# Final combine of the routed experts: order of the row gathers and the semaphores that hand them to the vector engine

A Trainium2 kernel in raw Bass, reviewed for correctness before it was run.

## The reference

~~~python
import numpy as np
import jax
import jax.numpy as jnp
def _softmax(x, axis=-1):
    return jax.nn.softmax(x, axis=axis)
def _gelu(x):
    return jax.nn.gelu(x, approximate=True)
def _silu(x):
    return jax.nn.silu(x)
def _sigmoid(x):
    return jax.nn.sigmoid(x)
def _layernorm(x, axis=-1, eps=1e-05):
    m = jnp.mean(x, axis=axis, keepdims=True)
    v = jnp.var(x, axis=axis, keepdims=True)
    return (x - m) / jnp.sqrt(v + eps)
def _scatter_add(tgt, idx, src, axis=0):
    return tgt.at[idx].add(src)
def _segment_sum(src, seg, n):
    return jax.ops.segment_sum(src, seg, n)
kernel_name = 'mk_decoder_preln_d1_seqx_r8_a13c59'
def setup_inputs(seed: int=0):
    np.random.seed(seed)
    _w = jnp.asarray
    def _rec_inputs():
        import jax
        import jax.numpy as jnp
        _rk = jax.random.key(seed)
        x = -0.000125 + 0.9999 * jax.random.normal(jax.random.fold_in(_rk, 1), (4, 256, 256), jnp.float32)
        _lenS = 256 - jax.random.randint(jax.random.fold_in(_rk, 7), (4,), 0, max(1, 256 // 4) + 1, jnp.int32)
        _lenS2 = 256 - jax.random.randint(jax.random.fold_in(_rk, 8), (4,), 0, max(1, 256 // 4) + 1, jnp.int32)
        itok_BxS_13_99985 = jax.random.randint(jax.random.fold_in(_rk, 11), (4, 256), 13, 99986, jnp.int32)
        _ctx_2048P = jax.random.normal(jax.random.fold_in(_rk, 12), (4, 16, 256), jnp.float32)
        _ctx_2048c = jax.random.dirichlet(jax.random.fold_in(_rk, 512), 0.3 * jnp.ones((16,), jnp.float32), (4, 256))
        _ctx_2048t = jnp.einsum('bsk,bkd->bsd', _ctx_2048c, _ctx_2048P)
        _ctx_2048t = _ctx_2048t * jax.lax.rsqrt(jnp.mean(jnp.square(_ctx_2048t)) + 1e-12) * 0.953939
        ctx_2048 = 6.82029e-06 + 0.0200006 * (_ctx_2048t + 0.3 * jax.random.normal(jax.random.fold_in(_rk, 612), (4, 256, 256), jnp.float32))
        return (x, itok_BxS_13_99985, ctx_2048)
    x, itok_BxS_13_99985, ctx_2048 = _rec_inputs()
    def _L0_attn_setup():
        import jax, jax.numpy as jnp
        import numpy as np
        BLOCK = 32
        NUM_HEADS = 16
        HEAD_DIM = 128
        FP4_GRID = jnp.array([0.0, 0.5, 1.0, 1.5, 2.0, 3.0, 4.0, 6.0], dtype=jnp.float32)
        def quantize_to_mxfp4(w, block_size=BLOCK):
            D, F = w.shape
            blocks = w.reshape(D // block_size, block_size, F)
            amax = jnp.max(jnp.abs(blocks), axis=1)
            e = jnp.floor(jnp.log2(jnp.maximum(amax, 1e-12) / 6.0))
            scale = jnp.exp2(e)
            v = blocks / scale[:, None, :]
            idx = jnp.argmin(jnp.abs(jnp.abs(v)[..., None] - FP4_GRID), axis=-1)
            codes = jnp.sign(v) * FP4_GRID[idx]
            return (codes.reshape(D, F).astype(jnp.float32), scale.astype(jnp.float32))
        def _mxfp4_matmul(x, codes, scales, block_size=BLOCK):
            w = codes * jnp.repeat(scales, block_size, axis=0)
            return x @ w
        key = jax.random.key(seed)
        ks = jax.random.split(key, 9)
        B, S, D = (2, 256, 256)
        feat = NUM_HEADS * HEAD_DIM
        x = jax.random.normal(ks[0], (B, S, D), dtype=jnp.float32)
        def make_w(k, din, dout):
            w = jax.random.normal(k, (din, dout), dtype=jnp.float32) * (1.0 / np.sqrt(din))
            return quantize_to_mxfp4(w, BLOCK)
        wq_codes, wq_scales = make_w(ks[1], D, feat)
        wk_codes, wk_scales = make_w(ks[2], D, feat)
        wv_codes, wv_scales = make_w(ks[3], D, feat)
        wo_codes, wo_scales = make_w(ks[4], feat, D)
        bq = jnp.zeros((feat,), jnp.float32)
        bk = jnp.zeros((feat,), jnp.float32)
        bv = jnp.zeros((feat,), jnp.float32)
        bo = jnp.zeros((D,), jnp.float32)
        return {'x': x, 'wq_codes': wq_codes, 'wq_scales': wq_scales, 'bq': bq, 'wk_codes': wk_codes, 'wk_scales': wk_scales, 'bk': bk, 'wv_codes': wv_codes, 'wv_scales': wv_scales, 'bv': bv, 'wo_codes': wo_codes, 'wo_scales': wo_scales, 'bo': bo}
    _L0_attn_all = _L0_attn_setup()
    _L0_attn_in = {k: v for k, v in _L0_attn_all.items() if k in ('wq_codes', 'wq_scales', 'bq', 'wk_codes', 'wk_scales', 'bk', 'wv_codes', 'wv_scales', 'bv', 'wo_codes', 'wo_scales', 'bo')}
    del _L0_attn_all
    def _L0_xattn_setup():
        import jax, jax.numpy as jnp
        import numpy as np
        B, S, D = (4, 512, 256)
        E = 4
        F = 1024 // E
        VOCAB = 12500
        key = jax.random.key(seed)
        k1, k2, k3, k4, k5 = jax.random.split(key, 5)
        hidden_states = jax.random.normal(k1, (B, S, D), dtype=jnp.float32)
        token_ids = jax.random.randint(k2, (B, S), 0, VOCAB, dtype=jnp.int64)
        Wg = jax.random.normal(k3, (E, F, D), dtype=jnp.float32) * 0.02
        Wu = jax.random.normal(k4, (E, F, D), dtype=jnp.float32) * 0.02
        Wd = jax.random.normal(k5, (E, D, F), dtype=jnp.float32) * 0.02
        return {'hidden_states': hidden_states, 'token_ids': token_ids, 'Wg': Wg, 'Wu': Wu, 'Wd': Wd}
    _L0_xattn_all = _L0_xattn_setup()
    _L0_xattn_in = {k: v for k, v in _L0_xattn_all.items() if k in ()}
    del _L0_xattn_all
    def _L0_ffn_setup():
        import jax, jax.numpy as jnp
        import numpy as np
        E = 32
        K = 4
        H = 256
        I = 128
        RSF = 1.0
        B, S = (2, 128)
        def _mlp(x, wg, wu, wd):
            return jax.nn.silu(x @ wg) * (x @ wu) @ wd
        key = jax.random.key(seed)
        ks = jax.random.split(key, 9)
        sc = 0.02
        return {'x': jax.random.normal(ks[0], (B, S, H), jnp.float32), 'router_w': jax.random.normal(ks[1], (E, H), jnp.float32) * sc, 'bias': jnp.zeros((E,), jnp.float32), 'w_gate': jax.random.normal(ks[2], (E, H, I), jnp.float32) * sc, 'w_up': jax.random.normal(ks[3], (E, H, I), jnp.float32) * sc, 'w_down': jax.random.normal(ks[4], (E, I, H), jnp.float32) * sc, 'sw_gate': jax.random.normal(ks[5], (H, I), jnp.float32) * sc, 'sw_up': jax.random.normal(ks[6], (H, I), jnp.float32) * sc, 'sw_down': jax.random.normal(ks[7], (I, H), jnp.float32) * sc}
    _L0_ffn_all = _L0_ffn_setup()
    _L0_ffn_in = {k: v for k, v in _L0_ffn_all.items() if k in ('router_w', 'bias', 'w_gate', 'w_up', 'w_down', 'sw_gate', 'sw_up', 'sw_down')}
    del _L0_ffn_all
    return {'x': x, 'itok_BxS_13_99985': itok_BxS_13_99985, 'ctx_2048': ctx_2048, 'L0_attn_wq_codes': _L0_attn_in['wq_codes'], 'L0_attn_wq_scales': _L0_attn_in['wq_scales'], 'L0_attn_bq': _L0_attn_in['bq'], 'L0_attn_wk_codes': _L0_attn_in['wk_codes'], 'L0_attn_wk_scales': _L0_attn_in['wk_scales'], 'L0_attn_bk': _L0_attn_in['bk'], 'L0_attn_wv_codes': _L0_attn_in['wv_codes'], 'L0_attn_wv_scales': _L0_attn_in['wv_scales'], 'L0_attn_bv': _L0_attn_in['bv'], 'L0_attn_wo_codes': _L0_attn_in['wo_codes'], 'L0_attn_wo_scales': _L0_attn_in['wo_scales'], 'L0_attn_bo': _L0_attn_in['bo'], 'L0_ffn_router_w': _L0_ffn_in['router_w'], 'L0_ffn_bias': _L0_ffn_in['bias'], 'L0_ffn_w_gate': _L0_ffn_in['w_gate'], 'L0_ffn_w_up': _L0_ffn_in['w_up'], 'L0_ffn_w_down': _L0_ffn_in['w_down'], 'L0_ffn_sw_gate': _L0_ffn_in['sw_gate'], 'L0_ffn_sw_up': _L0_ffn_in['sw_up'], 'L0_ffn_sw_down': _L0_ffn_in['sw_down']}
def reference(x, itok_BxS_13_99985, ctx_2048, L0_attn_wq_codes, L0_attn_wq_scales, L0_attn_bq, L0_attn_wk_codes, L0_attn_wk_scales, L0_attn_bk, L0_attn_wv_codes, L0_attn_wv_scales, L0_attn_bv, L0_attn_wo_codes, L0_attn_wo_scales, L0_attn_bo, L0_ffn_router_w, L0_ffn_bias, L0_ffn_w_gate, L0_ffn_w_up, L0_ffn_w_down, L0_ffn_sw_gate, L0_ffn_sw_up, L0_ffn_sw_down):
    import jax
    import jax.numpy as jnp
    def _L0_attn_ref(x, wq_codes, wq_scales, bq, wk_codes, wk_scales, bk, wv_codes, wv_scales, bv, wo_codes, wo_scales, bo):
        import jax, jax.numpy as jnp
        import numpy as np
        BLOCK = 32
        NUM_HEADS = 16
        HEAD_DIM = 128
        FP4_GRID = jnp.array([0.0, 0.5, 1.0, 1.5, 2.0, 3.0, 4.0, 6.0], dtype=jnp.float32)
        def quantize_to_mxfp4(w, block_size=BLOCK):
            D, F = w.shape
            blocks = w.reshape(D // block_size, block_size, F)
            amax = jnp.max(jnp.abs(blocks), axis=1)
            e = jnp.floor(jnp.log2(jnp.maximum(amax, 1e-12) / 6.0))
            scale = jnp.exp2(e)
            v = blocks / scale[:, None, :]
            idx = jnp.argmin(jnp.abs(jnp.abs(v)[..., None] - FP4_GRID), axis=-1)
            codes = jnp.sign(v) * FP4_GRID[idx]
            return (codes.reshape(D, F).astype(jnp.float32), scale.astype(jnp.float32))
        def _mxfp4_matmul(x, codes, scales, block_size=BLOCK):
            w = codes * jnp.repeat(scales, block_size, axis=0)
            return x @ w
        B, S, D = x.shape
        q = _mxfp4_matmul(x, wq_codes, wq_scales) + bq
        k = _mxfp4_matmul(x, wk_codes, wk_scales) + bk
        v = _mxfp4_matmul(x, wv_codes, wv_scales) + bv
        q = q.reshape(B, S, NUM_HEADS, HEAD_DIM)
        k = k.reshape(B, S, NUM_HEADS, HEAD_DIM)
        v = v.reshape(B, S, NUM_HEADS, HEAD_DIM)
        scores = jnp.einsum('bqhd,bkhd->bhqk', q, k) / jnp.sqrt(jnp.float32(HEAD_DIM))
        attn = jax.nn.softmax(scores, axis=-1)
        out = jnp.einsum('bhqk,bkhd->bqhd', attn, v).reshape(B, S, NUM_HEADS * HEAD_DIM)
        return _mxfp4_matmul(out, wo_codes, wo_scales) + bo
    def _L0_xattn_ref(hidden_states, token_ids, Wg, Wu, Wd):
        import jax, jax.numpy as jnp
        import numpy as np
        B, S, D = (4, 512, 256)
        E = 4
        F = 1024 // E
        VOCAB = 12500
        tokens_per_expert = VOCAB // E
        tid = jnp.clip(token_ids, 0, VOCAB - 1)
        expert_ids = jnp.minimum(tid // tokens_per_expert, E - 1)
        out = jnp.zeros_like(hidden_states)
        for e in range(E):
            g = jax.nn.silu(jnp.einsum('bsd,fd->bsf', hidden_states, Wg[e]))
            u = jnp.einsum('bsd,fd->bsf', hidden_states, Wu[e])
            y = jnp.einsum('bsf,df->bsd', g * u, Wd[e])
            out = jnp.where((expert_ids == e)[..., None], y, out)
        return out
    def _L0_ffn_ref(x, router_w, bias, w_gate, w_up, w_down, sw_gate, sw_up, sw_down):
        import jax, jax.numpy as jnp
        import numpy as np
        E = 32
        K = 4
        H = 256
        I = 128
        RSF = 1.0
        B, S = (2, 128)
        def _mlp(x, wg, wu, wd):
            return jax.nn.silu(x @ wg) * (x @ wu) @ wd
        b, s, h = x.shape
        xs = x.reshape(-1, h)
        T = xs.shape[0]
        logits = xs @ router_w.T
        scores = jax.nn.sigmoid(logits)
        _, idx = jax.lax.top_k(scores + bias[None, :], K)
        w = jnp.take_along_axis(scores, idx, axis=1)
        w = w / (w.sum(-1, keepdims=True) + 1e-20) * RSF
        combine = jnp.zeros((T, E), scores.dtype).at[jnp.arange(T)[:, None], idx].add(w)
        def body(acc, ws):
            wg, wu, wd, c = ws
            return (acc + _mlp(xs, wg, wu, wd) * c[:, None], None)
        out, _ = jax.lax.scan(body, jnp.zeros_like(xs), (w_gate, w_up, w_down, combine.T))
        out = out + _mlp(xs, sw_gate, sw_up, sw_down)
        return out.reshape(b, s, h)
    x = x + _L0_attn_ref(_layernorm(x, axis=-1), L0_attn_wq_codes, L0_attn_wq_scales, L0_attn_bq, L0_attn_wk_codes, L0_attn_wk_scales, L0_attn_bk, L0_attn_wv_codes, L0_attn_wv_scales, L0_attn_bv, L0_attn_wo_codes, L0_attn_wo_scales, L0_attn_bo)
    x = x + _L0_xattn_ref(_layernorm(x, axis=-1), itok_BxS_13_99985, ctx_2048, ctx_2048, ctx_2048)
    x = x + _L0_ffn_ref(_layernorm(x, axis=-1), L0_ffn_router_w, L0_ffn_bias, L0_ffn_w_gate, L0_ffn_w_up, L0_ffn_w_down, L0_ffn_sw_gate, L0_ffn_sw_up, L0_ffn_sw_down)
    return x
_drawn_inputs = setup_inputs
def setup_inputs(seed=0):
    import zlib
    import numpy as np
    out = dict(_drawn_inputs(seed))
    spreads = {'L0_attn_bq': (0.0, 0.8),
     'L0_attn_bk': (0.0, 0.8),
     'L0_attn_bv': (0.0, 0.1),
     'L0_attn_bo': (0.0, 0.1),
     'L0_ffn_bias': (0.0, 0.8)}
    factors = {'L0_attn_wq_scales': 3.339,
     'L0_attn_wk_scales': 3.339,
     'L0_attn_wv_scales': 3.007,
     'L0_ffn_router_w': 8.0,
     'L0_ffn_w_gate': 8.0,
     'L0_ffn_w_up': 8.0,
     'L0_ffn_w_down': 8.0,
     'L0_ffn_sw_gate': 4.89,
     'L0_ffn_sw_up': 4.783,
     'L0_ffn_sw_down': 4.812}
    for name, (base, spread) in spreads.items():
        noise = np.random.default_rng([zlib.crc32(name.encode()), seed]).standard_normal(out[name].shape)
        drawn = base * np.exp(spread * noise) if base else spread * noise
        out[name] = jnp.asarray(drawn.astype(out[name].dtype))
    for name, factor in factors.items():
        out[name] = (out[name] * factor).astype(out[name].dtype)
    return out
~~~

## The kernel before

This version passed the check below.

Parts that the change does not touch are left out, as marked.

~~~python
from contextlib import ExitStack
import concourse.bass as bass
from concourse import mybir
F32 = mybir.dt.float32
F32R = mybir.dt.float32r
F16 = mybir.dt.float16
BF16 = mybir.dt.bfloat16
U32 = mybir.dt.uint32
I32 = mybir.dt.int32
ALU = mybir.AluOpType
ACT = mybir.ActivationFunctionType
AX = mybir.AxisListType
P = 128
T = 1024
D = 256
NT = T // P
KT = D // P
B, S = 4, 256
H, HD = 16, 128
FEAT = H * HD
QB = 32
G = H // 2
PAIRS = 2 * B
SCALE = float(HD) ** -0.5
EPS = 1e-5
NROUTE = 4
VOCAB = 12500
HALF = 512
NH = T // HALF
NE, TOPK, FI = 32, 4, 128
SLOTS = 128
TILES = (T * TOPK + NE * (SLOTS - 1)) // SLOTS + 1
STEPS = 8
TRIPS = TILES // STEPS
LAST = 3
PACK = 4
assert TRIPS * STEPS == TILES == 64 and STEPS == 2 * PACK
CH = TOPK * NT
EW = 3 * D
Q, K, V, W = 0, 1, 2, 3
# ... lines 41 to 61 left out
PREP_SLOTS = {1: H0, 5: VC, 6: H1, 7: WC}
TURN, ATTEND = 2, 3
DRAIN = ATTEND
PRO_TILES = [("next", Q, 0, 0), ("next", K, 0, 0), ("next", Q, 0, 1), ("next", K, 0, 1)]
class Plan:
    def __init__(self, g):
# ... lines 68 to 73 left out
        start = 4 + 16 * g
        for i, slot in enumerate(self.slots):
            for place, t in enumerate(slot):
                if t is not None:
                    self.tiles.append((i, t, start + n, n, place))
# ... lines 79 to 83 left out
    def of_slot(self, i, place):
        if i < 0:
            return [] if self.first else [(("prev", K, 0, 1), None, 1, False)]
        return [(t, number, pos, s >= PAIRS) for s, t, number, pos, at in self.tiles if s == i and at == place]
    def pair(self, i):
        return self.g * PAIRS + i
    def qk_count(self, t):
# ... lines 91 to 129 left out
def decoder_layer(nc, a, out):
    ctx = ExitStack()
    with ctx:
        def sb(name, shape, dt=F32):
            return ctx.enter_context(nc.sbuf_tensor(name, shape, dt))
        def sem(name):
            return ctx.enter_context(nc.semaphore(name))
        bank = [ctx.enter_context(nc.psum_tensor(f"bank{n}", [P, HALF], F32)) for n in range(8)]
        bS, bP, bO, bJ = bank[0:2], bank[2:4], bank[4:6], bank[6:8]
        Z_BANKS = bank[2:6]
        ENDS = [bank[0:2], bank[6:8]]
# ... lines 141 to 175 left out
        pT_lo = sb("pT_lo", [P, 2, 2, S], F32R)
        yg = [nc.alloc_sbuf_tensor_at(f"yg{n}", [P, 2, NT, D], F32, offset=at) for n, at in enumerate(yg_at)]
        rmax = sb("rmax", [P, 2, 2])
        nmax = sb("nmax", [P, 2, 2])
# ... lines 180 to 213 left out
        topi = later("topi", [P, NT, 8], U32)
        chosen = later("chosen", [P, TOPK, NT], F16)
        many_at = cursor[0]
        iota_e = later("iota_e", [P, NE, CH], F16)
        iota_s = later("iota_s", [P, SLOTS, CH], F16)
        iota_tc = later("iota_tc", [P, TILES, CH], F16)
        tok_id = later("tok_id", [P, TILES, CH], F16)
        hot = later("hot", [P, NE, TOPK, NT], F16)
        two = later("two", [P, NE, 2, NT], F16)
        work = later("work", [P, NE, TOPK, NT])
        member = later("member", [P, NT, NE], BF16)
        count = later("count", [NE, 1])
# ... lines 226 to 234 left out
        place = later("place", [P, NE, NT])
        slot_f = later("slot_f", [P, TOPK, NT])
        slot_i = later("slot_i", [P, TOPK, NT], I32)
        part_i = later("part_i", [P, 2, CH], I32)
        part_h = later("part_h", [P, 2, CH], F16)
        gain = later("gain", [P, TOPK, NT])
        gsum = later("gsum", [P, NT])
        source = later("source", [P, TILES], I32)
# ... lines 243 to 250 left out
        xg_last = [nc.alloc_sbuf_tensor_at(f"xg_last{n}", [P, STEPS, D], F32, offset=at)
                   for n, at in enumerate((xg_at, one_hot_at, one_hot_at + STEPS * D * 4))]
        assert LAST == len(xg_last) and one_hot_at + 2 * STEPS * D * 4 <= arena_end
        gact = x_in[:, :, :].rearrange("p (a t) d -> p a (t d)", a=4)
        gm = prob[:, :, :, :].rearrange("p a q k -> p a (q k)")
        gu_hi = pT_hi[:, :, :, :].rearrange("p a q k -> p a (q k)")
        gu_lo = pT_lo[:, :, :, :].rearrange("p a q k -> p a (q k)")
        zeros = sb("zeros", [1, P], BF16)
        d_x = [sem(f"d_x{half}") for half in range(2)]
        d_b, d_bo, d_ids, d_cw = sem("d_b"), sem("d_bo"), sem("d_ids"), sem("d_cw")
        d_w = [sem(f"d_w{c}") for c in range(4)]
        d_out = sem("d_out")
        p_const = sem("p_const")
        p_mask = sem("p_mask")
        p_many = sem("p_many")
        p_wm = sem("p_wm")
        a_wh = sem("a_wh")
        p_wl = sem("p_wl")
        v_ln = sem("v_ln")
        a_sd = sem("a_sd")
        t_ln, a_ln, v_lnlo = sem("t_ln"), sem("a_ln"), sem("v_lnlo")
        t_b, v_b = sem("t_b"), sem("v_b")
        t_sc = sem("t_sc")
        v_m1, v_max = sem("v_m1"), sem("v_max")
        a_exp = sem("a_exp")
        v_ri, v_p = sem("v_ri"), sem("v_p")
        t_pT, a_pT, v_pT = sem("t_pT"), sem("a_pT"), sem("v_pT")
        t_o, a_o, v_o = sem("t_o"), sem("a_o"), sem("v_o")
        t_j = sem("t_j")
        a_qk, v_qk = sem("a_qk"), sem("v_qk")
        a_v, v_v = sem("a_v"), sem("v_v")
        v_w = sem("v_w")
        a_c, v_c = sem("a_c"), sem("v_c")
        t_z, a_z = sem("t_z"), sem("a_z")
        p_gm, v_t = sem("p_gm"), sem("v_t")
        a_g, v_g = sem("a_g"), sem("v_g")
        t_y, v_y = sem("t_y"), sem("v_y")
        d_r, d_sw, d_h = sem("d_r"), sem("d_sw"), sem("d_h")
        d_m = sem("d_m")
        t_rw, v_rw = sem("t_rw"), sem("v_rw")
        a_hf, v_hf = sem("a_hf"), sem("v_hf")
        t_r, a_r, v_r = sem("t_r"), sem("a_r"), sem("v_r")
        t_gu, a_s, v_h = sem("t_gu"), sem("a_s"), sem("v_h")
        t_hT, a_hT, t_dn = sem("t_hT"), sem("a_hT"), sem("t_dn")
        v_sh, a_y = sem("v_sh"), sem("a_y")
        t_x, v_x = sem("t_x"), sem("v_x")
        d_g = [sem(f"d_g{u}") for u in range(STEPS)]
        d_y = [sem(f"d_y{u}") for u in range(STEPS)]
        d_spare = sem("d_spare")
        d_gl = [sem(f"d_gl{n}") for n in range(LAST * STEPS)]
        d_yg = [sem(f"d_yg{t}") for t in range(NT)]
        v_own = sem("v_own")
        p_src, v_cmb = sem("p_src"), sem("v_cmb")
        bX, bG, bH, bY = bank[0:2], bank[2:4], bank[4:6], bank[6:8]
        SH = NT
        h_dram = nc.dram_tensor("h_dram", (T, D), F32, kind="Internal").ap()
        y_dram = nc.dram_tensor("y_dram", (TILES * SLOTS, D), F32, kind="Internal").ap()
        x_rows = a["x"].rearrange("b s d -> (b s) d").rearrange("(t p) d -> p t d", p=P)
        out_rows = out.rearrange("b s d -> (b s) d").rearrange("(t p) d -> p t d", p=P)
        codes = [a[f"w{n}_codes"].rearrange("(t p) n -> p t n", p=P) for n in "qkv"]
        scales = [a[f"w{n}_scales"] for n in "qkv"]
        wo_codes = a["wo_codes"].rearrange("(h p) n -> p h n", p=P)
        def load_chunk(eng, c, g, parts=(Q, K)):
            def spread(rows):
                return rows.unsqueeze(1).to_broadcast([rows.shape[0], QB, rows.shape[1]])
            if c in (H0, H1):
                col = g * (2 * HD) + (0 if c == H0 else HD)
                for m in parts:
                    j = (Q, K).index(m)
                    eng.dma_start(st_c[c][:, KT * j:KT * j + KT, :], codes[m][:, :, bass.ds(col, HD)]).then_inc(d_w[c], 16)
                    for kt in range(KT):
                        eng.dma_start(st_s[c][:, KT * j + kt, :],
                                      spread(scales[m][kt * 4:kt * 4 + 4, bass.ds(col, HD)])).then_inc(d_w[c], 16)
            elif c == VC:
                col = g * (2 * HD)
                dst_c = st_c[c][:, :, :].rearrange("p (t n) e -> p t (n e)", t=KT)
                dst_s = st_s[c][:, :, :].rearrange("p (t n) e -> p t (n e)", t=KT)
                eng.dma_start(dst_c, codes[V][:, :, bass.ds(col, 2 * HD)]).then_inc(d_w[c], 16)
                for kt in range(KT):
                    eng.dma_start(dst_s[:, kt, :],
                                  spread(scales[V][kt * 4:kt * 4 + 4, bass.ds(col, 2 * HD)])).then_inc(d_w[c], 16)
            else:
                dst_c = st_c[c][:, :, :].rearrange("p (h n) e -> p h (n e)", h=2)
                dst_s = st_s[c][:, :, :].rearrange("p (h n) e -> p h (n e)", h=2)
                eng.dma_start(dst_c, wo_codes[:, bass.ds(g * 2, 2), :]).then_inc(d_w[c], 16)
                for hp in range(2):
                    eng.dma_start(dst_s[:, hp, :],
                                  spread(a["wo_scales"][bass.ds(g * 8 + hp * 4, 4), :])).then_inc(d_w[c], 16)
        DMAS = {H0: 6, VC: 3, H1: 6, WC: 3}
        HT = NT // 2
        LN_STEPS = 2 * HT + 1 + 5 + HT
        R_MEMBER, R_TILES, R_PAST, R_HOT, R_EXPERT, R_SOURCE = 1, 2, 3, 4, 5, 6
        BEHIND = 3
        RSTEPS = 2 * NROUTE * KT
        def routed(n):
            return n // (NROUTE * KT), n // KT % NROUTE, n % KT
        block = ctx.enter_context(nc.Block())
        @block.sync
        def _(sp):
            def load_x(eng, half):
                ts = slice(half * HT, (half + 1) * HT)
                eng.dma_start(x_in[:, ts, :], x_rows[:, ts, :]).then_inc(d_x[half], 16)
            load_x(sp, 0)
            load_chunk(sp, H0, 0, (Q,))
            load_x(sp, 1)
            load_chunk(sp, H1, 0)
            load_chunk(sp, VC, 0)
            sp.dma_start(cw[:, :, :, :], a["ctx"].rearrange("e (t p) d -> p e t d", p=P)).then_inc(d_cw, 16)
            load_chunk(sp, WC, 0)
            sp.dma_start(bo_b[:, :], a["bo"].unsqueeze(0).to_broadcast([P, D])).then_inc(d_bo, 16)
            sp.dma_start(ids[:, :], a["tok"].rearrange("b s -> (b s)").unsqueeze(0).to_broadcast([P, T])).then_inc(d_ids, 16)
            sp.dma_start(rw_rows[:, :], a["router_w"]).then_inc(d_r, 16)
            sp.dma_start(rb[:, :], a["bias"].unsqueeze(0).to_broadcast([P, NE])).then_inc(d_r, 16)
            sp.dma_start(sgu[:, :, 0, :], a["sw_gate"].rearrange("(t p) i -> p t i", p=P)).then_inc(d_sw, 16)
            sp.dma_start(sgu[:, :, 1, :], a["sw_up"].rearrange("(t p) i -> p t i", p=P)).then_inc(d_sw, 16)
            sp.dma_start(sdn[:, :], a["sw_down"]).then_inc(d_sw, 16)
            for c, n in ((H0, 1), (H1, 2), (VC, 3)):
                sp.wait_ge(p_wl, n)
                load_chunk(sp, c, 1)
            def reload(g, chunks):
                for c in chunks:
                    sp.wait_ge(p_wl, g * 4 + 3 + {H0: 1, VC: 2, H1: 3, WC: 4}[c])
                    load_chunk(sp, c, g + (1 if c == WC else 2))
            reload(0, (H0, VC, H1, WC))
            with sp.Fori(1, G - 2) as g:
                reload(g, (H0, VC, H1, WC))
            reload(G - 2, (WC,))
            spare = y_dram[T * TOPK:TILES * SLOTS, :].rearrange("(n r) d -> n r d", r=T)
            for n in range(TILES * SLOTS // T - TOPK):
                sp.dma_start(spare[n], a["x"].rearrange("b s d -> (b s) d")).then_inc(d_spare, 16)
            sp.wait_ge(v_w, 4 * G + 1)
            EB = NE // 4
            for q in range(4):
                es = slice(q * EB, (q + 1) * EB)
                gate = a["w_gate"][es, :, :].rearrange("e (t p) i -> p e t i", p=P)
                up = a["w_up"][es, :, :].rearrange("e (t p) i -> p e t i", p=P)
                down = a["w_down"][es, :, :].rearrange("e p d -> p e d")
                gu = moe_w[:, es, 0:2 * D].rearrange("p e (t m) -> p e t m", t=KT)
                for t in range(KT):
# ... lines 390 to 392 left out
            for half in range(2):
                ts = slice(half * HT, (half + 1) * HT)
                sp.wait_ge(v_ln, (4 + half + 1) * LN_STEPS)
                sp.dma_start(h_dram.rearrange("(t p) d -> p t d", p=P)[:, ts, :], h_row[:, ts, :]).then_inc(d_h, 16)
            sp.wait_ge(d_spare, 16 * (TILES * SLOTS // T - TOPK))
            for u in range(STEPS):
                sp.sem_inc(d_y[u], 16)
            def store(it):
                for u in range(STEPS):
                    sp.wait_ge(a_y, it * STEPS + u + 1)
                    sp.dma_start(y_dram[bass.ds((it * STEPS + u) * SLOTS, SLOTS), :], ysb[:, u, :]).then_inc(d_y[u], 16)
            with sp.Fori(0, TRIPS) as it:
                store(it)
            for t in range(0, NT, 2):
                sp.wait_ge(v_cmb, (t + 2) * TOPK)
                sp.dma_start(out_rows[:, t:t + 2, :], x_acc[:, t:t + 2, :]).then_inc(d_out, 16)
            sp.wait_ge(d_out, 16 * (NT // 2))
# ... lines 410 to 412 left out
        def _(pool):
# ... lines 414 to 422 left out
            pool.affine_select(out=ident[:, :], in_=ident[:, :], compare_op=ALU.not_equal, fill=1.0,
                               base=0, pattern=[[-1, P]], channel_multiplier=1).then_inc(p_const, 1)
            for n, nm in enumerate(("bq", "bk", "bv")):
                pool.dma_start(b_rows[n * H:(n + 1) * H, :], a[nm].rearrange("(h d) -> h d", d=HD)).then_inc(d_b, 16)
            for n, c in enumerate((H0, H1, VC)):
                prep(c, n + 1, 16 * DMAS[c])
            def add_bias():
# ... lines 430 to 463 left out
                    if pl.first and c == H0:
                        add_bias()
                    if pl.first and c == WC:
                        constants()
            over_groups(pool, body)
            pool.wait_ge(p_mask, 2 * NROUTE - 2)
            for n in range(RSTEPS):
                half, e, ft = routed(n)
                pool.wait_ge(a_z, n + 1)
                pool.tensor_tensor(gact[:, n % 4, :], gact[:, n % 4, :], mask[:, e, half * HALF:(half + 1) * HALF],
                                   ALU.mult).then_inc(p_gm, 1)
            pool.wait_ge(t_y, RSTEPS)
            pool.iota(iota_e[:, :, :], pattern=[[1, NE], [0, CH]], base=0, channel_multiplier=0,
                      allow_small_or_imprecise_dtypes=True).then_inc(p_many, 1)
            pool.iota(iota_s[:, :, :], pattern=[[1, SLOTS], [0, CH]], base=0, channel_multiplier=0,
                      allow_small_or_imprecise_dtypes=True).then_inc(p_many, 1)
            pool.iota(iota_tc[:, :, :], pattern=[[1, TILES], [0, CH]], base=0, channel_multiplier=0,
                      allow_small_or_imprecise_dtypes=True).then_inc(p_many, 1)
            pool.iota(tok_id[:, :, :].rearrange("p s (k t) -> p s k t", k=TOPK), pattern=[[0, TILES], [0, TOPK], [P, NT]],
                      base=0, channel_multiplier=1, allow_small_or_imprecise_dtypes=True).then_inc(p_many, 1)
            pool.wait_ge(d_h, 32)
            pool.wait_ge(v_r, R_SOURCE)
            def gathers(it, first):
                for u in range(STEPS):
                    index = source[:, u:u + 1]
                    if not first:
                        wait(pool, t_x, (it - 1) * STEPS + (u + PACK if u % PACK == 0 else u + 1))
                        if u % PACK == 0:
                            pool.tensor_copy(src[:, u:u + PACK], source[:, bass.ds(it * STEPS + u, PACK)]).then_inc(p_src, 1)
                            wait(pool, p_src, (it - 1) * (STEPS // PACK) + u // PACK + 1)
                        apart(pool)
                        index = src[:, u:u + 1]
                    pool.indirect_dma_start(out=xg[:, u, :], out_offset=None, in_=h_dram,
                                            in_offset=bass.IndirectOffsetOnAxis(ap=index, axis=0)).then_inc(d_g[u], 16)
            gathers(0, True)
            with pool.Fori(1, TRIPS - LAST) as it:
                gathers(it, False)
            pool.wait_ge(t_gu, SH)
            for n in range(LAST * STEPS):
                index = source[:, (TRIPS - LAST) * STEPS + n:(TRIPS - LAST) * STEPS + n + 1]
                pool.indirect_dma_start(out=xg_last[n // STEPS][:, n % STEPS, :], out_offset=None, in_=h_dram,
                                        in_offset=bass.IndirectOffsetOnAxis(ap=index, axis=0)).then_inc(d_gl[n], 16)
            tiles = pool.value_load(used[0:1, 0:1], min_val=1, max_val=TILES)
            for u in range(STEPS):
                pool.wait_ge(d_y[u], (tiles + (STEPS - 1 - u)) // STEPS * 16 + 16)
            apart(pool)
            for t in range(NT):
                for k in range(TOPK):
                    pool.indirect_dma_start(out=yg[k // 2][:, k % 2, t, :], out_offset=None, in_=y_dram,
                                            in_offset=bass.IndirectOffsetOnAxis(ap=slot_i[:, k, t:t + 1], axis=0)).then_inc(d_yg[t], 16)
        def ln_vector(dve, n, half, src):
            base = (2 * n + half) * LN_STEPS
            tiles = range(half * HT, (half + 1) * HT)
            hs = slice(half * HT, (half + 1) * HT)
            def statistics():
                for t in tiles:
                    dve.bn_stats(bn[:, t, :], src[:, t, :]).then_inc(v_ln, 1)
            def variances():
                for i, t in enumerate(tiles):
                    dve.wait_ge(v_ln, base + i + 1)
                    dve.bn_aggr(mv[:, t, :], bn[:, t, :]).then_inc(v_ln, 1)
                dve.wait_ge(v_ln, base + 2 * HT)
                dve.tensor_scalar(var[:, hs], mv[:, hs, 1], EPS, None, ALU.add).then_inc(v_ln, 1)
            def reciprocals():
                dve.wait_ge(a_sd, 2 * n + half + 1)
                k = base + 2 * HT + 1
                dve.reciprocal(rstd[:, hs], sd[:, hs]).then_inc(v_ln, 1)
                dve.wait_ge(v_ln, k + 1)
                dve.tensor_tensor(nt1[:, hs], rstd[:, hs], rstd[:, hs], ALU.mult).then_inc(v_ln, 1)
                dve.wait_ge(v_ln, k + 2)
                dve.tensor_tensor(nt1[:, hs], nt1[:, hs], var[:, hs], ALU.mult).then_inc(v_ln, 1)
                dve.wait_ge(v_ln, k + 3)
                dve.tensor_scalar(nt1[:, hs], nt1[:, hs], -0.5, 1.5, ALU.mult, ALU.add).then_inc(v_ln, 1)
                dve.wait_ge(v_ln, k + 4)
                dve.tensor_tensor(rstd[:, hs], rstd[:, hs], nt1[:, hs], ALU.mult).then_inc(v_ln, 1)
                dve.wait_ge(v_ln, k + 5)
            def rows():
                for t in tiles:
                    dve.tensor_scalar(h_row[:, t, :], src[:, t, :], mv[:, t, 0:1], rstd[:, t:t + 1],
                                      ALU.subtract, ALU.mult).then_inc(v_ln, 1)
            return statistics, variances, reciprocals, rows
        def ln_scalar(act, n, half):
            act.wait_ge(v_ln, (2 * n + half) * LN_STEPS + 2 * HT + 1)
            hs = slice(half * HT, (half + 1) * HT)
            act.activation(sd[:, hs], var[:, hs], ACT.Sqrt).then_inc(a_sd, 1)
        def ln_tensor(pe, n, half, banks):
            for kt in range(KT):
                for i in range(HT):
                    t = half * HT + i
                    pe.wait_ge(v_ln, (2 * n + half + 1) * LN_STEPS - HT + i + 1)
                    mm = pe.transpose(banks[kt][:, i * P:i * P + P], h_row[:, t, kt * P:kt * P + P], ident[:, :])
                mm.then_inc(t_ln, 1)
        def ln_high(act, n, half, banks):
            for kt in range(KT):
                act.wait_ge(t_ln, 4 * n + 2 * half + kt + 1)
                act.copy(hT_hi[:, kt, half * HALF:(half + 1) * HALF], banks[kt][:, :]).then_inc(a_ln, 1)
# ... lines 560 to 564 left out
        FIRST = [bank[2:4], bank[4:6]]
        @block.tensor
        def _(pe):
# ... lines 568 to 576 left out
            def proj_tile(pl, tile, number, pos, final=False):
# ... lines 578 to 608 left out
                else:
                    if n == 0:
                        wait(pe, p_wl, pl.weights(WC, 0) if final else (pl.g - 1) * 4 + 3 + 4)
                    wait(pe, v_o, pl.pair(PAIRS if final else 0) - B + n + 1)
                    for i in range(2):
                        t = 2 * n + i
# ... lines 615 to 620 left out
            def scores(pl, i):
                p = pl.pair(i)
                wait(pe, a_exp, p - 1 if not (pl.first and i < 2) else 0)
                hp, b = i // B, i % B
# ... lines 625 to 632 left out
            def turn(pl, i):
                p = pl.pair(i)
                wait(pe, v_p, p + 1)
                wait(pe, v_pT, p - 1 if not (pl.first and 0 <= i < 2) else 0)
# ... lines 637 to 641 left out
            def attend(pl, i):
                p = pl.pair(i)
                wait(pe, v_pT, p + 1)
                wait(pe, v_o, p - 1 if not (pl.first and 0 <= i < 2) else 0)
# ... lines 646 to 651 left out
                mm.then_inc(t_o, 1)
            for pos, t in enumerate(PRO_TILES):
                if pos == 1:
                    ln_tensor(pe, 0, 1, FIRST[1])
# ... lines 656 to 709 left out
            def gate_up(n, e, xT_of):
                for kt in range(KT):
                    w = sgu[:, kt, :, :].rearrange("p a i -> p (a i)") if e is None else \
                        moe_w[:, :, :].rearrange("p e m -> p (e m)")[:, bass.ds(e + kt * 2 * FI, 2 * FI)]
                    mm = pe.matmul(bG[n % 2][:, 0:2 * FI], xT_of(kt), w, start=kt == 0, stop=kt == KT - 1)
                mm.then_inc(t_gu, 1)
            def hidden_turn(n):
                pe.transpose(bH[n % 2][:, 0:SLOTS], hid[:, n % 2, :], ident[:, :]).then_inc(t_hT, 1)
            def down(n, e):
                w = moe_w[:, :, :].rearrange("p e m -> p (e m)")[:, bass.ds(e + 2 * D, D)]
                pe.matmul(bY[n % 2][:, 0:D], hidT[:, n % 2, :], w, start=True, stop=True).then_inc(t_dn, 1)
            def shared_gate_up(n):
# ... lines 722 to 788 left out
            def load_experts(word, first):
                apart(pe)
                pe.reg_load(at[first:first + PACK], column_of[0:1, bass.ds(word * PACK, PACK)])
            def column(tile):
                return pe.snap(at[tile % STEPS], min_val=0, max_val=(NE - 1) * EW)
# ... lines 794 to 839 left out
        def _(act):
# ... lines 841 to 850 left out
            def proj_high(pl, t, number, pos):
# ... lines 852 to 859 left out
                if kind == "v":
                    if n == 0:
                        wait(act, t_o, pl.pair(0))
                    act.copy(v_hi[:, 2 * n:2 * n + 2, :, :].rearrange("p t h d -> p (t h d)"), src[:, :]).then_inc(a_v, 1)
                    return
                g_h = 0 if pl is None else (pl.g + (1 if kind == "next" else 0)) * 2 + hp
                if n == 0 and pl is not None:
                    wait(act, t_sc, pl.pair(B) if kind == "next" else pl.pair(0))
                apart(act)
                act.activation(qk_hi[:, hp, m, n * HALF:(n + 1) * HALF], src[:, :], ACT.Identity,
                               bias=b_col[:, bass.ds(g_h + m * H, 1)]).then_inc(a_qk, 1)
            for pos, t in enumerate(PRO_TILES):
                if pos == 1:
                    ln_high(act, 0, 1, FIRST[1])
                proj_high(None, t, pos, pos)
            weights_high(VC, 3)
            def body(pl):
                for i in range(PAIRS + (DRAIN + 1 if pl.last else 0)):
                    if i < PAIRS:
                        p = pl.pair(i)
                        wait(act, v_max, p + 1)
                        wait(act, t_pT, p - 3 if not (pl.first and i < 4) else 0)
# ... lines 882 to 888 left out
                    if not (pl.first and i < TURN) and i < PAIRS + TURN:
                        j = i - TURN
                        wait(act, t_pT, pl.pair(j) + 1)
                        wait(act, t_o, pl.pair(j) - 1 if not (pl.first and j < 2) else 0)
                        act.copy(pT_hi[:, j % 2, :, :].rearrange("p a b -> p (a b)"), bP[j % 2][:, :]).then_inc(a_pT, 1)
                    if not (pl.first and i < ATTEND) and i < PAIRS + ATTEND:
                        j = i - ATTEND
                        hp, b = (j % PAIRS) // B, j % B
                        wait(act, t_o, pl.pair(j) + 1)
                        if hp == 0 and not pl.first and 0 <= j < PAIRS:
                            wait(act, t_j, pl.w_tile_number(b) + 1)
                        head = pl.g * 2 + (hp if j >= 0 else hp - 2) + 2 * H
                        apart(act)
                        act.activation(oT_hi[:, hp, b * S:(b + 1) * S], bO[j % 2][:, 0:S], ACT.Identity,
                                       bias=b_col[:, bass.ds(head, 1)]).then_inc(a_o, 1)
                    for t, number, pos, final in pl.of_slot(i, 1):
                        proj_high(pl, t, number, pos)
# ... lines 906 to 976 left out
        def _(dve):
# ... lines 978 to 990 left out
            def proj_low(pl, t, number, pos, final=False):
# ... lines 992 to 1008 left out
                else:
                    wait(dve, a_qk, pos + 1 if pl is None else pl.qk_count(t))
                    g_h = 0 if pl is None else (pl.g + (1 if kind == "next" else 0)) * 2 + hp
                    dve.scalar_tensor_tensor(out=qk_lo[:, hp, m, n * HALF:(n + 1) * HALF], in0=src[:, :],
                                             scalar=b_col[:, bass.ds(g_h + m * H, 1)],
                                             in1=qk_hi[:, hp, m, n * HALF:(n + 1) * HALF],
                                             op0=ALU.add, op1=ALU.subtract).then_inc(v_qk, 1)
            for pos, t in enumerate(PRO_TILES):
                if pos == 1:
                    ln_low(dve, 0, 1, FIRST[1])
                proj_low(None, t, pos, pos)
            def body(pl):
                for i in range(PAIRS + (DRAIN + 2 if pl.last else 0)):
                    if i < PAIRS:
                        p = pl.pair(i)
                        wait(dve, t_sc, p + 1)
                        dve.tensor_reduce(rmax[:, i % 2, :], bS[i % 2][:, :].rearrange("p (q k) -> p q k", q=2),
# ... lines 1026 to 1031 left out
                    if not (pl.first and i < 1) and i < PAIRS + 1:
                        j = i - 1
                        wait(dve, a_exp, pl.pair(j) + 1)
                        dve.reciprocal(rinv[:, j % 2, :], rsum[:, j % 2, :]).then_inc(v_ri, 1)
                        wait(dve, v_ri, pl.pair(j) + 1)
                        for qt in range(2):
                            sc = dve.tensor_scalar(prob[:, j % 4, qt, :], prob[:, j % 4, qt, :],
# ... lines 1039 to 1042 left out
                    if not (pl.first and i < TURN) and i < PAIRS + TURN:
                        j = i - TURN
                        wait(dve, a_pT, pl.pair(j) + 1)
                        dve.tensor_tensor(pT_lo[:, j % 2, :, :].rearrange("p a b -> p (a b)"), bP[j % 2][:, :],
                                          pT_hi[:, j % 2, :, :].rearrange("p a b -> p (a b)"), ALU.subtract).then_inc(v_pT, 1)
                    if not (pl.first and i < ATTEND) and i < PAIRS + ATTEND:
                        j = i - ATTEND
                        hp, b = (j % PAIRS) // B, j % B
                        wait(dve, a_o, pl.pair(j) + 1)
                        head = pl.g * 2 + (hp if j >= 0 else hp - 2) + 2 * H
                        dve.scalar_tensor_tensor(out=oT_lo[:, hp, b * S:(b + 1) * S], in0=bO[j % 2][:, 0:S],
                                                 scalar=b_col[:, bass.ds(head, 1)], in1=oT_hi[:, hp, b * S:(b + 1) * S],
                                                 op0=ALU.add, op1=ALU.subtract).then_inc(v_o, 1)
                    if pl.last and i == PAIRS + 2:
# ... lines 1057 to 1122 left out
            add_shared(0)
            own(dve.tensor_copy(chosen[:, :, :], topi[:, :, 0:TOPK].rearrange("p t k -> p k t")))
            product(4, 4)
            dve.wait_ge(p_many, 1)
# ... lines 1127 to 1151 left out
            own(dve.tensor_tensor(work[:, :, :, :], hot[:, :, :, :],
                                  place[:, :, :].unsqueeze(2).to_broadcast([P, NE, TOPK, NT]), ALU.mult))
            own(dve.tensor_reduce(slot_f[:, :, :], work[:, :, :, :].rearrange("p e k t -> p k t e"), AX.X, ALU.add))
            own(dve.tensor_copy(slot_i[:, :, :], slot_f[:, :, :]))
            flat = slot_i[:, :, :].rearrange("p k t -> p (k t)")
            dve.tensor_scalar(part_i[:, 0, :], flat, 7, None, ALU.logical_shift_right)
            own(dve.tensor_scalar(part_i[:, 1, :], flat, SLOTS - 1, None, ALU.bitwise_and))
            own(dve.tensor_copy(part_h[:, :, :], part_i[:, :, :]))
            dve.wait_ge(p_many, 4)
            dve.tensor_tensor(in_slot[:, :, :], iota_s[:, :, :], part_h[:, 1, :].unsqueeze(1).to_broadcast([P, SLOTS, CH]),
                              ALU.is_equal)
            own(dve.tensor_tensor(in_tile[:, :, :], iota_tc[:, :, :], part_h[:, 0, :].unsqueeze(1).to_broadcast([P, TILES, CH]),
                                  ALU.is_equal))
            dve.tensor_tensor(in_tile[:, :, :], in_tile[:, :, :], tok_id[:, :, :], ALU.mult).then_inc(v_r, 1)
            dve.wait_ge(t_r, 4)
            dve.tensor_copy(used[:, :], bank[2][0:1, TILES:TILES + 1])
            own(dve.tensor_scalar(expert[:, :], bank[2][0:1, 0:TILES], float(NE - 1), None, ALU.min))
            dve.tensor_scalar(column_of[:, :], expert[:, :], float(EW), None, ALU.mult).then_inc(v_r, 1)
            add_shared(5)
            dve.wait_ge(t_r, 5)
            dve.tensor_copy(source[:, :], bank[0][:, 0:TILES]).then_inc(v_r, 1)
            for t in (6, 7):
                add_shared(t)
            def row_copy(j, u):
                wait(dve, t_x, j + 1)
                wait(dve, t_gu, j - 1 + SH)
                dve.tensor_copy(xT[:, u % 2, :], bX[u % 2][:, 0:D]).then_inc(v_x, 1)
            own(dve.tensor_tensor(work[:, :, :, :], hot[:, :, :, :],
                                  score[:, :, :].rearrange("p t e -> p e t").unsqueeze(2).to_broadcast([P, NE, TOPK, NT]),
                                  ALU.mult))
            own(dve.tensor_reduce(gain[:, :, :], work[:, :, :, :].rearrange("p e k t -> p k t e"), AX.X, ALU.add))
            row_copy(0, 0)
            own(dve.tensor_reduce(gsum[:, :], gain[:, :, :].rearrange("p k t -> p t k"), AX.X, ALU.add))
            own(dve.tensor_scalar(gsum[:, :], gsum[:, :], 1e-20, None, ALU.add))
            own(dve.reciprocal(gsum[:, :], gsum[:, :]))
            own(dve.tensor_tensor(gain[:, :, :], gain[:, :, :], gsum[:, :].unsqueeze(1).to_broadcast([P, TOPK, NT]), ALU.mult))
            def trip(it, last):
                for u in range(STEPS):
                    j = it * STEPS + u
                    if u < STEPS - 1 or not last:
                        row_copy(j + 1, u + 1)
                    product(u, j + SH)
            with dve.Fori(0, TRIPS - 1) as it:
                trip(it, False)
            trip(TRIPS - 1, True)
            dve.wait_ge(v_sh, NT)
            for n in range(NT * TOPK):
                t, k = n // (2 * TOPK) * 2 + n % 2, n // 2 % TOPK
                dve.wait_ge(d_yg[t], TOPK * 16)
                wait(dve, v_cmb, n - 1 if k else 0)
                dve.scalar_tensor_tensor(out=x_acc[:, t, :], in0=yg[k // 2][:, k % 2, t, :], scalar=gain[:, k, t:t + 1],
                                         in1=x_acc[:, t, :], op0=ALU.mult, op1=ALU.add).then_inc(v_cmb, 1)
_INS = {"x": "x", "tok": "itok_BxS_13_99985", "ctx": "ctx_2048",
        **{n: f"L0_attn_{n}" for n in ("wq_codes", "wq_scales", "bq", "wk_codes", "wk_scales", "bk",
                                       "wv_codes", "wv_scales", "bv", "wo_codes", "wo_scales", "bo")},
        **{n: f"L0_ffn_{n}" for n in ("router_w", "bias", "w_gate", "w_up", "w_down",
                                      "sw_gate", "sw_up", "sw_down")}}
def kernel(**inputs):
    import numpy as _np
    import concourse.bacc as _bacc
    from concourse import mybir as _mybir
    from concourse.bass_utils import run_bass_kernel_spmd as _run
    nc = _bacc.Bacc("TRN2", target_bir_lowering=False, num_devices=1)
    arrays, args = {}, {}
    for short, name in _INS.items():
        arr = _np.ascontiguousarray(inputs[name])
        arrays[f"in_{short}"] = arr
        args[short] = nc.dram_tensor(f"in_{short}", arr.shape, _mybir.dt.from_np(arr.dtype), kind="ExternalInput").ap()
    out = nc.dram_tensor("out_0", (B, S, D), _mybir.dt.float32, kind="ExternalOutput").ap()
    decoder_layer(nc, args, out)
    r = _run(nc, [arrays], core_ids=[0])
    return r.results[0]["out_0"]
~~~

## The change

The last phase gathers each token's four expert rows from `y_dram` and adds them into `x_acc`, weighted by `gain`. The change issues the gathers in the order in which the vector engine consumes them, using one shared list `combine_order`. It also splits each token tile's completion semaphore into one per pair of experts. The first accumulations can then start after two gathers of a tile rather than all four, so gather latency overlaps with the arithmetic.

~~~diff
--- before.py
+++ after.py
@@ -297,9 +297,9 @@
         d_g = [sem(f"d_g{u}") for u in range(STEPS)]
         d_y = [sem(f"d_y{u}") for u in range(STEPS)]
         d_spare = sem("d_spare")
         d_gl = [sem(f"d_gl{n}") for n in range(LAST * STEPS)]
-        d_yg = [sem(f"d_yg{t}") for t in range(NT)]
+        d_yg = [[sem(f"d_yg{t}_{pair}") for pair in range(2)] for t in range(NT)]
         v_own = sem("v_own")
         p_src, v_cmb = sem("p_src"), sem("v_cmb")
         bX, bG, bH, bY = bank[0:2], bank[2:4], bank[4:6], bank[6:8]
         SH = NT
@@ -339,8 +339,9 @@
         DMAS = {H0: 6, VC: 3, H1: 6, WC: 3}
         HT = NT // 2
         LN_STEPS = 2 * HT + 1 + 5 + HT
         R_MEMBER, R_TILES, R_PAST, R_HOT, R_EXPERT, R_SOURCE = 1, 2, 3, 4, 5, 6
+        combine_order = [(n // (2 * TOPK) * 2 + n % 2, n // 2 % TOPK) for n in range(NT * TOPK)]
         BEHIND = 3
         RSTEPS = 2 * NROUTE * KT
         def routed(n):
             return n // (NROUTE * KT), n // KT % NROUTE, n % KT
@@ -506,12 +507,11 @@
             tiles = pool.value_load(used[0:1, 0:1], min_val=1, max_val=TILES)
             for u in range(STEPS):
                 pool.wait_ge(d_y[u], (tiles + (STEPS - 1 - u)) // STEPS * 16 + 16)
             apart(pool)
-            for t in range(NT):
-                for k in range(TOPK):
-                    pool.indirect_dma_start(out=yg[k // 2][:, k % 2, t, :], out_offset=None, in_=y_dram,
-                                            in_offset=bass.IndirectOffsetOnAxis(ap=slot_i[:, k, t:t + 1], axis=0)).then_inc(d_yg[t], 16)
+            for t, k in combine_order:
+                pool.indirect_dma_start(out=yg[k // 2][:, k % 2, t, :], out_offset=None, in_=y_dram,
+                                        in_offset=bass.IndirectOffsetOnAxis(ap=slot_i[:, k, t:t + 1], axis=0)).then_inc(d_yg[t][k // 2], 16)
         def ln_vector(dve, n, half, src):
             base = (2 * n + half) * LN_STEPS
             tiles = range(half * HT, (half + 1) * HT)
             hs = slice(half * HT, (half + 1) * HT)
@@ -1194,11 +1194,10 @@
             with dve.Fori(0, TRIPS - 1) as it:
                 trip(it, False)
             trip(TRIPS - 1, True)
             dve.wait_ge(v_sh, NT)
-            for n in range(NT * TOPK):
-                t, k = n // (2 * TOPK) * 2 + n % 2, n // 2 % TOPK
-                dve.wait_ge(d_yg[t], TOPK * 16)
+            for n, (t, k) in enumerate(combine_order):
+                dve.wait_ge(d_yg[t][k // 2], TOPK // 2 * 16)
                 wait(dve, v_cmb, n - 1 if k else 0)
                 dve.scalar_tensor_tensor(out=x_acc[:, t, :], in0=yg[k // 2][:, k % 2, t, :], scalar=gain[:, k, t:t + 1],
                                          in1=x_acc[:, t, :], op0=ALU.mult, op1=ALU.add).then_inc(v_cmb, 1)
 _INS = {"x": "x", "tok": "itok_BxS_13_99985", "ctx": "ctx_2048",
~~~

## The check

The check is the build for the chip, then a run in the instruction-level simulator with its race detector on. The run must end, and the outputs must be finite and agree with the reference within bounds. The ways it can end:

A. it passes
B. a data race: two accesses to the same memory (SBUF, PSUM or DRAM) that nothing orders, a PSUM bank conflict among them
C. a semaphore race: a wait that different increments can meet, or an increment or clear that is not ordered with a wait and can change what the wait sees
D. deadlock or hang: instructions wait on each other for ever, whether the build finds the cycle, the simulator stops, or the run times out
E. NaN or inf turns up in an output or on the way
F. wrong values: finite, but they differ from the reference by more than the check allows
G. a read of memory that was never written or still holds another tile's data, or an access out of bounds
H. the build refuses the kernel: no space, an operand or instruction that the hardware rules do not allow, or a check of the builder such as low-precision accumulation
I. the chip stops the program with an error

## The review, before the run

**Order and coverage.** `combine_order` has `NT * TOPK` = 32 entries with `t = n // 8 * 2 + n % 2` and `k = n // 2 % 4`. For n = 0..7 it yields (0,0),(1,0),(0,1),(1,1),(0,2),(1,2),(0,3),(1,3). For n = 8..15 the same pattern runs on tiles 2 and 3, up to tiles 6 and 7. Each (t, k) appears exactly once, so all 32 slices `yg[k // 2][:, k % 2, t, :]` are written. The vector loop previously computed the same formula, so its arithmetic order is unchanged.

**Counts on `d_yg`.** `d_yg[t][0]` receives 16 from k = 0 and 16 from k = 1. `d_yg[t][1]` receives 16 from k = 2 and 16 from k = 3. The wait is `TOPK // 2 * 16` = 32, the full total. Two gathers in flight share a semaphore, and the Trainium skill's DMA page warns that a partial count does not say which transfer landed. Here the threshold is the sum of both, so no subset can satisfy it. There is no loop around this phase, so nothing needs clearing or rebasing.

**RAW on `yg`.** The reader of (t, k) waits on `d_yg[t][k // 2]`, the semaphore its own gather increments. The indices match on both sides. No slice is read under the other pair's semaphore.

**WAR on the memory under `yg`.** `yg` is laid over earlier buffers by `alloc_sbuf_tensor_at`, which makes this the riskiest storage. All pool-side waits, including the `d_y[u]` waits built from `tiles`, still precede the first gather. Every gather has the same predecessors as before, and the set of bytes written is the same. The first write to `yg[1]` moves from third to fifth place, which is later. No old accessor loses an ordering edge.

**DRAM read of `y_dram`.** The `d_y[u]` threshold, `(tiles + 7 - u) // 8 * 16 + 16`, is untouched and still precedes all gathers. `slot_i` is ready by the earlier `v_r` wait and is not rewritten.

**Transitive order into the vector engine.** The old first combine waited for four gathers; the new one waits for two. Either kind carries all of the pool engine's earlier waits, because all gathers follow them in program order. The earlier start still follows `trip(TRIPS - 1, True)` and `dve.wait_ge(v_sh, NT)`.

**Accumulation chain.** `wait(dve, v_cmb, n - 1 if k else 0)`: the previous update of tile t is at n − 2, and its completion brings `v_cmb` to n − 1. For n = 2 it waits for 1, for n = 7 it waits for 6. Correct and unchanged.

**Output stores.** The sync engine waits for `v_cmb` at 8, 16, 24, 32. Tiles t and t+1 finish inside each block of eight, so these remain exact.

**Deadlock.** The pool engine waits for nothing from the combine while issuing gathers, and every vector wait has its two producers.

**Python scope.** `combine_order` is defined in `decoder_layer` before either engine body. Its comprehension variable does not leak. The names `d_yg{t}_{pair}` do not collide with the `d_y{u}` names. In the shown code only the two edited places use `d_yg`.

**Resources.** The semaphores created in the shown code go from 125 to 133, plus whatever the block takes for itself. The skill overview gives 256 per core, some of which the runtime reserves. This is the place that deserves the least trust, since the builder's usable limit is not shown, but eight more should fit. No SBUF or PSUM allocation changes.

**Numerics.** Operands, order and dtypes of each accumulation are identical, so results should match the earlier version.

Chances: A 92%, B 2%, C 1%, D 1%, E 0.5%, F 1%, G 0.5%, H 1.5%, I 0.5%.

Forecast: A.

## The result

The version passed the check.

## Why

The change keeps every copy and every arithmetic operation. It alters the issue order of 32 gathers and how finely their completion is reported. It holds because each read still waits for the complete total of a semaphore that its own gather increments.

**Gather to combine, through `yg`.** The gather of (t, k) ends with `.then_inc(d_yg[t][k // 2], 16)`. Its reader waits with `dve.wait_ge(d_yg[t][k // 2], TOPK // 2 * 16)`, which is 32. Exactly two gathers feed each semaphore: k = 0, 1 for pair 0 and k = 2, 3 for pair 1. The value 32 is therefore the whole total, and both transfers have landed.

- A wait of 16 would have let a mixture of the two transfers' increments release the reader, or the sibling's alone.
- The old threshold `TOPK * 16` = 64 would never have been reached, and the vector engine would have hung.
- An increment on `d_yg[t][k % 2]` with the wait left at `k // 2` would have left k = 1 without a wait on its own gather's increment. Its read would then wait on semaphore 0, which the gathers k = 0 and k = 2 had filled.

**Issue order.** `combine_order` begins (0,0), (1,0), (0,1), (1,1), (0,2), (1,2), (0,3), (1,3) and repeats that pattern for each later pair of tiles. The first combine needs the third gather issued, the second needs the fourth, and (0,2) needs the seventh. For the gathers, correctness does not rest on this order. Gathers in tile order with the split semaphores would satisfy the same waits, some with fewer gathers issued and some with more: (0,0) would need the second gather and (1,0) the sixth (not run). The gather order must merely name every (t, k) once, and it does. The order of the vector loop carries more, as the paragraph on accumulation and output shows.

**Reused memory under `yg`.** The `d_y[u]` waits and `apart(pool)` still stand before the whole gather loop. Permuting the gathers behind them removes no ordering edge from earlier users of those bytes. Moving a gather ahead of those waits would have risked reading rows of `y_dram` not yet stored.

**The combine running earlier.** It still follows `trip(TRIPS - 1, True)` and `dve.wait_ge(v_sh, NT)` on the vector engine. Any one gather also carries all the pool engine's earlier waits. In the old version too, the first combine could run while gathers of other tiles were in flight, so this kind of overlap is not new.

**Accumulation and output.** Tile t is updated every second n, so `wait(dve, v_cmb, n - 1 if k else 0)` covers the previous update of the same tile. Each block of eight finishes two tiles, which matches the store's `(t + 2) * TOPK` = 8, 16, 24, 32. A `combine_order` that finished all of tile 0 before tile 1 would have left `n - 1` one short of the previous update.

**Semaphores.** The listed ones rise from 125 to 133, and the build accepted them.

The evidence does not settle whether the change saves time. The offsets in `yg_at` and the body of `wait` are in parts left out, so the reuse argument rests on unchanged ordering and on the two passes.

## On a chip

The pass does not show how the gathers' real latencies compare with the vector work, so any gain from the earlier start is open on a chip (not run). That the full count of 32 means landed data on the chip too rests on the Trainium skill's page "DMA: Bandwidth & Descriptors", which says all 16 engines of a GpSimd-issued DMA post an increment and only the full total tells that everything has arrived.

## The review in hindsight

The forecast was right. The deciding step was to enumerate `combine_order`, count two increments of 16 for each semaphore, and compare that total with `TOPK // 2 * 16`. It also matched the index `k // 2` on both sides, which excludes a read released by the wrong pair.

The handling of reused memory was sound. It showed that every gather keeps the same predecessors, so the unseen offsets did not have to be known. The `v_cmb` distance of two and the store thresholds were worked out with numbers.

The place it trusted least, the number of semaphores, was a fair choice, since the builder's usable limit cannot be read from the code. Its count of 125 to 133 is correct for the listed names. No real flaw shows in the review.

## What to carry to other kernels

When one DMA completion semaphore is split into several, and the transfers on each are in flight together with nothing ordering them, recount each one: which transfers increment it, their sum, and whether every wait asks for exactly that sum with the same index expression as the increment. When DMAs are only reordered behind an unchanged set of waits, check that every slice is still written once and that no DMA crossed a wait. Where a consumer's wait on its own progress counts positions in the loop, as `n - 1` does here, recheck it against the distance between dependent entries of the order.
